# A change to a kernel

A Trainium2 kernel in raw Bass. Each change is traced through the code before it is run; then its result is given, and at the end why.

## The inputs

From the reference program:

~~~python
kernel_name = 'mk_prb_d1_jaxref_r8_5c19c8'
_drawn_inputs = setup_inputs
def setup_inputs(seed: int=0):
    np.random.seed(seed)
    _w = jnp.asarray
    def _L0_attn_setup():
        import jax, jax.numpy as jnp
        import numpy as np
        D_MODEL = 256
        N_HEADS = 16
        HEAD_DIM = D_MODEL // N_HEADS
        B, T = (2, 256)
        key = jax.random.key(seed)
        ks = jax.random.split(key, 9)
        s = 0.02
        x = jax.random.normal(ks[0], (B, T, D_MODEL), dtype=jnp.float32)
        Wq = jax.random.normal(ks[1], (N_HEADS, D_MODEL, HEAD_DIM), dtype=jnp.float32) * s
        bq = jax.random.normal(ks[2], (N_HEADS, HEAD_DIM), dtype=jnp.float32) * s
        Wk = jax.random.normal(ks[3], (N_HEADS, D_MODEL, HEAD_DIM), dtype=jnp.float32) * s
        bk = jax.random.normal(ks[4], (N_HEADS, HEAD_DIM), dtype=jnp.float32) * s
        Wv = jax.random.normal(ks[5], (N_HEADS, D_MODEL, HEAD_DIM), dtype=jnp.float32) * s
        bv = jax.random.normal(ks[6], (N_HEADS, HEAD_DIM), dtype=jnp.float32) * s
        Wo = jax.random.normal(ks[7], (D_MODEL, D_MODEL), dtype=jnp.float32) * s
        bo = jax.random.normal(ks[8], (D_MODEL,), dtype=jnp.float32) * s
        return {'x': x, 'Wq': Wq, 'bq': bq, 'Wk': Wk, 'bk': bk, 'Wv': Wv, 'bv': bv, 'Wo': Wo, 'bo': bo}
    _L0_attn_in = _L0_attn_setup()
    def _L0_ffn_setup():
        import jax, jax.numpy as jnp
        import numpy as np
        NUM_EXPERTS = 8
        TOP_K = 2
        HIDDEN = 256
        INTER = 256
        SWIGLU_LIMIT = 7.0
        BATCH, SEQ = (4, 256)
        key = jax.random.key(seed)
        k0, k1, k2, k3, k4 = jax.random.split(key, 5)
        x = jax.random.normal(k0, (BATCH, SEQ, HIDDEN), jnp.float32)
        Wr = jax.random.normal(k1, (HIDDEN, NUM_EXPERTS), jnp.float32) * 0.02
        Wg = jax.random.normal(k2, (NUM_EXPERTS, HIDDEN, INTER), jnp.float32) * 0.02
        Wu = jax.random.normal(k3, (NUM_EXPERTS, HIDDEN, INTER), jnp.float32) * 0.02
        Wd = jax.random.normal(k4, (NUM_EXPERTS, INTER, HIDDEN), jnp.float32) * 0.02
        return {'hidden_states': x, 'Wr': Wr, 'Wg': Wg, 'Wu': Wu, 'Wd': Wd}
    _L0_ffn_in = _L0_ffn_setup()
    _d = {'L0_attn_x': _L0_attn_in['x'], 'L0_attn_Wq': _L0_attn_in['Wq'], 'L0_attn_bq': _L0_attn_in['bq'], 'L0_attn_Wk': _L0_attn_in['Wk'], 'L0_attn_bk': _L0_attn_in['bk'], 'L0_attn_Wv': _L0_attn_in['Wv'], 'L0_attn_bv': _L0_attn_in['bv'], 'L0_attn_Wo': _L0_attn_in['Wo'], 'L0_attn_bo': _L0_attn_in['bo'], 'L0_ffn_Wr': _L0_ffn_in['Wr'], 'L0_ffn_Wg': _L0_ffn_in['Wg'], 'L0_ffn_Wu': _L0_ffn_in['Wu'], 'L0_ffn_Wd': _L0_ffn_in['Wd']}
    _x0 = _d['L0_attn_x']
    _d['L0_attn_x'] = jax.random.normal(jax.random.fold_in(jax.random.key(seed), 1), (2, 1024, 256), dtype=_x0.dtype)
    del _x0
    return _d
def setup_inputs(seed=0):
    import zlib
    import numpy as np
    out = dict(_drawn_inputs(seed))
    spreads = {}
    factors = {'L0_attn_Wq': 8.0,
     'L0_attn_bq': 8.0,
     'L0_attn_Wk': 8.0,
     'L0_attn_bk': 64.0,
     'L0_attn_Wv': 6.421,
     'L0_attn_bv': 8.0,
     'L0_attn_Wo': 5.035,
     'L0_attn_bo': 9.348,
     'L0_ffn_Wr': 5.46,
     'L0_ffn_Wg': 4.738,
     'L0_ffn_Wu': 4.684,
     'L0_ffn_Wd': 4.687}
    for name, (base, spread) in spreads.items():
        noise = np.random.default_rng([zlib.crc32(name.encode()), seed]).standard_normal(out[name].shape)
        drawn = base * np.exp(spread * noise) if base else spread * noise
        out[name] = jnp.asarray(drawn.astype(out[name].dtype))
    for name, factor in factors.items():
        out[name] = (out[name] * factor).astype(out[name].dtype)
    return out
~~~

## The kernel

This version passes the check below. Parts that the changes do not touch are left out, as marked.

~~~python
from contextlib import ExitStack
import concourse.bass as bass
import numpy as np
from concourse import mybir
F32 = mybir.dt.float32
BF16 = mybir.dt.bfloat16
I32 = mybir.dt.int32
U32 = mybir.dt.uint32
ALU = mybir.AluOpType
ACT = mybir.ActivationFunctionType
AX = mybir.AxisListType
P = 128
B, T, D = 2, 1024, 256
H, HD = 16, 16
E, F = 8, 256
N = B * T
NT = N // P
TB = T // P
DC = D // P
EPS = 1e-5
SCALE = HD ** -0.5
LIMIT = 7.0
NEG = -3.0e38
BANK = 512
UH = 4
G = H // UH
UNITS = B * G
PARTS = 3
Q_PARTS = (0, 1, 2, 0, 1, 0)
K_PARTS = (0, 0, 0, 1, 1, 2)
MAXROW = HD * len(Q_PARTS)
KROWS = MAXROW + PARTS
SLOTS = 3
VW = HD + 1
VROW = H * VW + 32 - VW
STEPS = [(c, j) for c in range(T // BANK) for j in range((c + 1) * BANK // P)]
NS = len(STEPS)
CHUNKS = [(h, i, s) for h in range(UH) for i in range(TB) for s in range(i * P // BANK + 1)]
NCH = len(CHUNKS)
CH_PER_STEP = 5
QKS = B * 2 * (H * HD // P) * (T // BANK)
MAX_TILES = 2 * N // P + E - 1
PAD = 4 * N
CONSTS = 6
EXPERTS_FROM, EXPERTS_TO = 21, 74
def step_span(n):
    c, j = STEPS[n]
    t0 = max(P * j, BANK * c)
    return t0, BANK * (c + 1) - t0
def diagonal(n):
    c, j = STEPS[n]
    return P * j >= BANK * c
DIAG = [sum(diagonal(m) for m in range(n)) for n in range(NS + 1)]
def qk_tile(k):
    return k // 8, k // 4 % 2, k // 2 % 2, k % 2
def make_plan():
    plan = [("ln", 0), ("ln", 1)] + [("xnt", q, c) for q in range(2) for c in range(DC)]
    for k in range(4):
        plan += [("qk", k), ("qk_lo", k)]
    plan += [("store", 0), ("store", 1), ("load", 0), ("ln", 2), ("ln", 3)]
    fill = [[("qk", 4), ("qk_lo", 4)], [("v", 0)], [("v", 1)], [("qk", 5), ("qk_lo", 5), ("store", 2)], [("v", 2)], [("v", 3)],
            [("qk", 6), ("qk_lo", 6)], [("v", 4)], [("v", 5)], [("qk", 7), ("qk_lo", 7), ("store", 3), ("load", 1)],
            [("v", 6)], [("v", 7)], [("xnt", 2, 0)], [("xnt", 2, 1)], [("xnt", 3, 0)], [("xnt", 3, 1)]]
    fill += [[("v", t)] for t in range(TB, NT)] + [[("top",)]]
    m = 0
    for f, items in enumerate(fill):
        plan += items
        upto = max(0, (f - 5)) * NCH // (len(fill) - 6)
        plan += [("nat", 0, i) for i in range(m, upto)]
        m = max(m, upto)
    plan += [("negate", 0), ("load", 2), ("neg", 0), ("route",), ("place",)]
    beside = {g: [[], [], [], [], []] for g in range(NS * UNITS + 1)}
    for k in range(8):
        beside[k][0] += [("qk", 8 + k)]
        beside[k][1] += [("qk_lo", 8 + k)]
        if k % 2:
            beside[k][2] += [("store", 4 + k // 2)]
        beside[k][3] += [("wgu", k)]
        beside[k + 9][3] += [("wd", k)]
    for i in range(NT):
        beside[3 + i * 2 // 3][4] += [("list", i)]
    beside[14][4] += [("list_load",)]
    beside[17][4] += [("token",)]
    beside[18][4] += [("gather", 0), ("gather", 1)]
    project_at = [G * NS + 1 + t // 2 for t in range(TB)]
    free = [g for g in range(EXPERTS_FROM, EXPERTS_TO) if g not in project_at[2:]]
    steps = [free[i * len(free) // MAX_TILES] for i in range(MAX_TILES)]
    beside[steps[0] - 1][4] += [("moe_x", 0)]
    for i, g in enumerate(steps):
        beside[g][0] += [("moe_gu", i)]
        beside[g][1] += [("moe_hid", i)]
        beside[g][2] += [("moe_h", i)]
        if i + 1 < MAX_TILES:
            beside[g][3] += [("moe_x", i + 1)]
        if i + 2 < MAX_TILES:
            beside[g][4] += [("gather", i + 2)]
        beside[g][4] += [("moe_y", i), ("scatter", i)]
    for t, g in enumerate(project_at):
        q = (2 if t < 2 else 0) + t % 2
        beside[g][q] += [("proj_t", t)]
        beside[g][q + 1] += [("proj", t)]
    z_from = EXPERTS_TO + 2
    for t in range(NT):
        beside[z_from + t][1] += [("z_load", t)]
        beside[z_from + t + 3][2] += [("sum", t)]
        if t < TB:
            beside[z_from + t + 3][3] += [("out", t)]
    for g in range(NS * UNITS):
        u, n = divmod(g, NS)
        chunks = [("nat", u + 1, m) for m in range(CH_PER_STEP * n, min(CH_PER_STEP * (n + 1), NCH))]
        if u + 1 == UNITS:
            chunks = []
        half = (u, 0) if n == 5 else (u - 1, 1) if n == 1 and u else None
        for q in range(UH + 1):
            plan += [("s", g, q)] if q < UH else [("pv", g - 1)] if g else []
            plan += chunks[q:q + 1]
            if chunks[q:q + 1] and chunks[q][2] == NCH - 1:
                plan += [("negate", u + 1)]
            if q == 1 and half:
                plan += [("norm", *half)]
            plan += beside[g][q]
            if q == 0 and n == NS - 2 and u + 1 < UNITS:
                plan += [("neg", u + 1)]
            if q == 0 and n == 0 and u and u + 2 < UNITS:
                plan += [("load", u + 2)]
            if g and n in (4, 0) and q == UH:
                plan += [("y_copy", (g - 1) // NS, 0 if n == 4 else 1)]
            if q == 0 and half:
                plan += [("y_t", *half)]
    last = UNITS - 1
    plan += [("pv", NS * UNITS - 1), ("y_copy", last, 1), ("y_t", last, 1), ("norm", last, 1)]
    plan += [("proj_t", TB)]
# ... lines 133 to 135 left out
PLAN = make_plan()
def bank_of(stage):
    kind = stage[0]
    if kind in ("xnt",):
        return stage[2] % 2
    if kind in ("qk", "v"):
        return stage[1] % 2
    if kind in ("route", "neg", "y_t", "moe_x", "moe_h", "moe_y", "proj_t"):
        return 0
    if kind in ("moe_gu", "proj"):
        return 1
    return None
FILLS = [[st for st in PLAN if bank_of(st) == bank] for bank in range(2)]
FILL_AT = {st: (bank, n) for bank in range(2) for n, st in enumerate(FILLS[bank])}
def build(nc, x_d, wqk_d, wvr_d, bqk_d, bv_d, wo_d, bo_d, wgu_d, wd_d, out_d):
    with ExitStack() as ctx:
        def sb(name, shape, dt=F32):
            return ctx.enter_context(nc.sbuf_tensor(name, shape, dt))
        def sem(name):
            return ctx.enter_context(nc.semaphore(name))
        xn_d = nc.dram_tensor("xn_rows", [N, D], F32).ap()
        qk_d = nc.dram_tensor("qk_parts", [2, PARTS, H, HD, N], BF16).ap()
        slot_d = nc.dram_tensor("slot_values", [MAX_TILES * P, 1], I32).ap()
        z_d = nc.dram_tensor("expert_rows", [2 * N, D], F32).ap()
        x = sb("x", [P, NT, D])
        xnt_moe = sb("xnt", [P, DC, N])
        wqk = sb("wqk", [P, 2, DC, H * HD])
# ... lines 163 to 172 left out
        stage = sb("stage", [P, 2, PARTS, T], BF16)
        resid = sb("resid", [P, 2, BANK])
        v = sb("v", [P, NT, VROW])
        packq = sb("packq", [P, SLOTS, UH, T], BF16)
        packk = sb("packk", [P, SLOTS, UH, T], BF16)
# ... lines 178 to 192 left out
        ones = sb("ones", [P, P], BF16)
# ... lines 194 to 199 left out
        top = sb("top", [P, NT, E])
# ... lines 201 to 212 left out
        place = sb("place", [P, NT, E])
# ... lines 214 to 224 left out
        token = sb("token", [P, MAX_TILES], I32)
        wgu = sb("wgu", [P, E * DC * 2 * F])
        wd = xnt_moe[:, :, :].rearrange("p c n -> p (c n)")
        xg = sb("xg", [P, 2, D])
        xgt = sb("xgt", [P, 2, DC, P])
# ... lines 230 to 235 left out
        ps_s = ctx.enter_context(nc.psum_tensor("ps_s", [P, 3, BANK], F32))
        ps_m = ctx.enter_context(nc.psum_tensor("ps_m", [P, 2, BANK], F32))
        ps_y = ctx.enter_context(nc.psum_tensor("ps_y", [P, BANK], F32))
        ps_w = ctx.enter_context(nc.psum_tensor("ps_w", [P, 2, BANK], F32))
        filled = [sem(f"filled{i}") for i in range(2)]
# ... lines 241 to 246 left out
        wd_in = sem("wd_in")
        consts = sem("consts")
        const_step = sem("const_step")
        ln_step = sem("ln_step")
        var_ready = sem("var_ready")
        rstd_ready = sem("rstd_ready")
        xn_ready = sem("xn_ready")
# ... lines 254 to 257 left out
        qk_lo = sem("qk_lo")
# ... lines 259 to 291 left out
        def wait_room(pe, stage):
            bank, n = FILL_AT[stage]
            if n:
                pe.wait_ge(freed[bank], n)
            return bank, filled[bank]
        def wait_filled(eng, stage):
            bank, n = FILL_AT[stage]
            eng.wait_ge(filled[bank], n + 1)
            return bank
        def wait_freed(eng, stage):
            bank, n = FILL_AT[stage]
            eng.wait_ge(freed[bank], n + 1)
        def walk(stages):
            for kind, *args in PLAN:
                if kind in stages:
                    stages[kind](*args)
        PACKS = 2 * len(Q_PARTS)
        def span_rows(q):
            return slice(4 * q, 4 * q + 4)
# ... lines 311 to 313 left out
            def store(w):
                b, grp, op, _ = qk_tile(2 * w)
                sp.wait_ge(qk_hi, 2 * w + 2)
                sp.wait_ge(qk_mid, 2 * w + 2)
                sp.wait_ge(qk_lo, 2 * w + 2)
                for part in range(PARTS):
                    dst = qk_d[op, part, 8 * grp:8 * grp + 8, :, T * b:T * b + T].rearrange("h d t -> (h d) t")
                    sp.dma_start(dst, stage[:, w % 2, part, :]).then_inc(qk_out[w % 2], 16)
# ... lines 322 to 333 left out
            def neg_rows(u):
                wait_freed(sp, ("neg", u))
                for part in range(PARTS):
                    dst = packq[MAXROW + part:MAXROW + part + 1, u % SLOTS, :, :]
                    sp.dma_start(dst.rearrange("o h (i t) -> o (h i) t", t=P),
                                 negt[32 * part:32 * part + 32, :]).then_inc(neg_in[u % SLOTS], 16)
            def load_wgu(e):
                w = E * DC * 2 * F // 8
                sp.dma_start(wgu[:, w * e:w * (e + 1)], wgu_d[:, w * e:w * (e + 1)]).then_inc(wgu_in, 16)
            def load_wd(e):
                w = E * DC * D // 8
                if e == 0:
                    for k in range(QKS - 2, QKS):
                        wait_freed(sp, ("qk", k))
                    for t in range(NT - 2, NT):
                        wait_freed(sp, ("v", t))
                sp.dma_start(wd[:, w * e:w * (e + 1)], wd_d[:, w * e:w * (e + 1)]).then_inc(wd_in, 16)
            def load_list():
                sp.wait_ge(list_out, 16 * 2 * NT)
                sp.dma_start(slots[:, :], slot_d.rearrange("(p i) o -> p (i o)", p=P)).then_inc(list_in, 16)
            def load_z(t):
                if t == 0:
                    for s in range(2):
                        sp.wait_ge(scatter_out[s], 16 * len(range(s, MAX_TILES, 2)))
                    for s in qk_out:
                        sp.wait_ge(s, 16 * PARTS * QKS // 4)
                if t >= 2:
                    sp.wait_ge(summed, t - 1)
                sp.dma_start(z[:, t % 2, :, :],
                             z_d[2 * P * t:2 * P * (t + 1), :].rearrange("(p k) d -> p k d", k=2)).then_inc(z_in[t % 2], 16)
            def store_out(t):
                if t < TB:
                    sp.wait_ge(summed, t + 1)
                else:
                    wait_freed(sp, ("proj", t))
                sp.dma_start(out_d[P * t:P * (t + 1), :], x[:, t, :]).then_inc(out_done, 16)
            def store_xn(q):
                sp.wait_ge(xn_ready, 4 * (q + 1))
                sp.dma_start(xn_d[P * 4 * q:P * 4 * (q + 1), :].rearrange("(t p) d -> p t d", p=P),
                             xn[:, span_rows(q), :]).then_inc(xn_out, 16)
# ... lines 374 to 382 left out
        def _(pool):
            steps = [0]
            def chain(ins):
                ins.then_inc(const_step, 1)
                steps[0] += 1
                pool.wait_ge(const_step, steps[0])
            def inverse_deviation(q):
                pool.wait_ge(var_ready, q + 1)
                pool.tensor_tensor(rstd[:, span_rows(q)], vareps[:, span_rows(q)], neghalf[:, :], ALU.pow)\
                    .then_inc(rstd_ready, 1)
# ... lines 393 to 395 left out
            chain(pool.affine_select(out=ident[:, :], in_=ident[:, :], compare_op=ALU.not_equal, fill=1.0, base=0,
                                     pattern=[[-1, P]], channel_multiplier=1))
            pool.tensor_copy(identb[:, :], ident[:, :]).then_inc(consts, 1)
            inverse_deviation(0)
            chain(pool.memset(maskrow[:, :], 0.0))
            pool.affine_select(out=maskrow[:, BANK - P:], in_=maskrow[:, BANK - P:], compare_op=ALU.is_ge, fill=NEG,
                               base=0, pattern=[[-1, P]], channel_multiplier=1).then_inc(consts, 1)
            inverse_deviation(1)
            chain(pool.memset(lower[:, :], 0.0))
            pool.affine_select(out=lower[:, :], in_=lower[:, :], compare_op=ALU.is_ge, fill=1.0, base=0,
                               pattern=[[-1, P]], channel_multiplier=1).then_inc(consts, 1)
            inverse_deviation(2)
            pool.memset(one8[:, :], 1.0)
# ... lines 409 to 412 left out
            pool.iota(iota_t[:, :], pattern=[[1, MAX_TILES]], base=0, channel_multiplier=0,
                      allow_small_or_imprecise_dtypes=True)
            pool.iota(slot_val[:, :, :], pattern=[[2 * P, NT], [1, 2]], base=0, channel_multiplier=2).then_inc(consts, 1)
            chain(pool.memset(v[:, :, :], 1.0))
            chain(pool.memset(packq[MAXROW:KROWS, :, :, :], 0.0))
            chain(pool.memset(packk[MAXROW:KROWS, :, :, :], 1.0))
            pool.memset(ones[:, :], 1.0).then_inc(consts, 1)
            def place_tokens(i):
                if i == 0:
                    pool.wait_ge(pos_ready, 1)
                    pool.wait_ge(list_init, 16)
                for k in range(2):
                    pool.indirect_dma_start(out=slot_d, out_offset=bass.IndirectOffsetOnAxis(ap=pos[:, k, i:i + 1], axis=0),
                                            in_=slot_val[:, i, k:k + 1], in_offset=None).then_inc(list_out, 16)
            def gather(i):
                if i == 0:
                    pool.wait_ge(token_ready, 1)
                    pool.wait_ge(xn_out, 16 * 4)
                if i >= 2:
                    wait_filled(pool, ("moe_x", i - 2))
                pool.indirect_dma_start(out=xg[:, i % 2, :], out_offset=None, in_=xn_d,
                                        in_offset=bass.IndirectOffsetOnAxis(ap=token[:, i:i + 1], axis=0))\
                    .then_inc(gather_in[i % 2], 16)
            def scatter(i):
                wait_freed(pool, ("moe_y", i))
                pool.indirect_dma_start(out=z_d, out_offset=bass.IndirectOffsetOnAxis(ap=slots[:, i:i + 1], axis=0),
                                        in_=yo[:, i % 2, :], in_offset=None, bounds_check=2 * N - 1, oob_is_err=False)\
                    .then_inc(scatter_out[i % 2], 16)
            def mask(g, h):
                u, n = divmod(g, NS)
                if h == UH - 1 and diagonal(n):
                    pool.wait_ge(probs_ready, UH * (g + 1))
                    cols = probs[:, g % 2, :, 0:P]
                    pool.affine_select(out=cols, in_=cols, compare_op=ALU.is_ge, fill=0.0, base=0,
                                       pattern=[[0, UH], [1, P]], channel_multiplier=-1).then_inc(probs_masked, 1)
            def zero_rows(u):
                if u >= SLOTS:
                    pool.wait_ge(scores_ready, UH * NS * (u - SLOTS + 1))
                    pool.wait_ge(probs_masked, DIAG[NS] * (u - 2))
                    pool.memset(packq[MAXROW:KROWS, u % SLOTS, :, :], 0.0).then_inc(maxrow_zero, 1)
                    pool.wait_ge(maxrow_zero, u - SLOTS + 1)
# ... lines 454 to 456 left out
            def copy_xnt(q, c):
                bank = wait_filled(act, ("xnt", q, c))
                act.copy(xnt_moe[:, c, 4 * P * q:4 * P * (q + 1)], ps_w[:, bank, :]).then_inc(freed[bank], 1)
            def qk_hi_part(k):
                _, grp, op, n = qk_tile(k)
                w = k // 2
                if k == 0:
                    act.wait_ge(wqk_in, 32)
                bank = wait_filled(act, ("qk", k))
                if w >= 2:
                    act.wait_ge(qk_out[w % 2], 16 * PARTS * (w // 2))
                act.activation(stage[:, w % 2, 0, BANK * n:BANK * (n + 1)], ps_w[:, bank, :], ACT.Identity,
                               bias=bqk[:, op, grp:grp + 1], scale=1.0).then_inc(qk_hi, 1)
            def qk_mid_part(k):
                wait_freed(act, ("qk", k))
                act.copy(stage[:, k // 2 % 2, 1, BANK * (k % 2):BANK * (k % 2 + 1)], resid[:, k % 2, :]).then_inc(qk_mid, 1)
            def gates():
                act.wait_ge(gate_logit, 1)
                act.activation(eg[:, :], dl[:, :], ACT.Exp).then_inc(gate_exp, 1)
            def exps(g, h):
                _, width = step_span(g % NS)
                k = UH * g + h
                act.wait_ge(scores_ready, k + 1)
                if g == 0 and h == 0:
                    act.wait_ge(xn_out, 16 * 4)
                if g >= 2 and h == 0:
                    act.wait_ge(pv_done, g - 1)
                act.activation(probs[:, g % 2, h, 0:width], ps_s[:, k % 3, 0:width], ACT.Exp, scale=SCALE)\
                   .then_inc(probs_ready, 1)
            def copy_y(u, c):
                act.wait_ge(pv_done, NS * u + (4 if c == 0 else NS))
                if 2 * u + c:
                    wait_filled(act, ("y_t", *divmod(2 * u + c - 1, 2)))
                act.copy(yraw[:, :], ps_y[:, :]).then_inc(y_raw, 1)
            def copy_yt(t):
                bank = wait_filled(act, ("proj_t", t))
                if t >= 2:
                    wait_filled(act, ("proj", t - 2))
                act.copy(yt[:, t % 2, :, :], ps_w[:, bank, 0:D].rearrange("p (a t) -> p a t", a=DC)).then_inc(freed[bank], 1)
            def copy_xgt(i):
                bank = wait_filled(act, ("moe_x", i))
                if i >= 2:
                    wait_filled(act, ("moe_gu", i - 2))
                act.copy(xgt[:, i % 2, :, :], ps_w[:, bank, 0:D].rearrange("p (c t) -> p c t", c=DC)).then_inc(freed[bank], 1)
            def silu_gate(i):
                bank = wait_filled(act, ("moe_gu", i))
                if i >= 2:
                    wait_freed(act, ("moe_gu", i - 2))
                act.activation(tanh[:, i % 2, :], ps_w[:, bank, 0:F], ACT.Tanh, scale=0.5).then_inc(tanh_ready, 1)
            def copy_hidt(i):
                bank = wait_filled(act, ("moe_h", i))
                if i >= 2:
                    wait_filled(act, ("moe_y", i - 2))
                act.copy(hidt[:, i % 2, :, :], ps_w[:, bank, 0:F].rearrange("p (c t) -> p c t", c=DC)).then_inc(freed[bank], 1)
            def copy_yo(i):
                bank = wait_filled(act, ("moe_y", i))
                if i >= 2:
                    act.wait_ge(scatter_out[i % 2], 16 * (i // 2))
                act.mul(yo[:, i % 2, :], ps_w[:, bank, 0:D], 0.5).then_inc(freed[bank], 1)
# ... lines 516 to 524 left out
        def _(dve):
            count = {}
            def chain(s, ins):
                ins.then_inc(s, 1)
                count[s.name] = count.get(s.name, 0) + 1
                dve.wait_ge(s, count[s.name])
# ... lines 531 to 543 left out
            def qk_resid_part(k):
                _, grp, op, n = qk_tile(k)
                bank, _ = FILL_AT[("qk", k)]
                dve.wait_ge(qk_hi, k + 1)
                if k >= 2:
                    dve.wait_ge(qk_lo, k - 1)
                dve.scalar_tensor_tensor(resid[:, k % 2, :], ps_w[:, bank, :], bqk[:, op, grp:grp + 1],
                                         stage[:, k // 2 % 2, 0, BANK * n:BANK * (n + 1)], ALU.add, ALU.subtract)\
                   .then_inc(freed[bank], 1)
            def qk_lo_part(k):
                w, n = divmod(k, 2)
                cols = slice(BANK * n, BANK * (n + 1))
                dve.wait_ge(qk_mid, k + 1)
                dve.tensor_tensor(stage[:, w % 2, 2, cols], resid[:, k % 2, :], stage[:, w % 2, 1, cols],
                                  ALU.subtract).then_inc(qk_lo, 1)
            def add_v_bias(t):
                if t == 0:
                    dve.wait_ge(wvr_in, 32)
                    dve.wait_ge(consts, CONSTS)
                bank = wait_filled(dve, ("v", t))
                dst = v[:, t, 0:H * VW].rearrange("p (h w) -> p h w", w=VW)[:, :, 0:HD]
                dve.tensor_tensor(dst, ps_w[:, bank, 0:H * HD].rearrange("p (h w) -> p h w", w=HD),
                                  bv[:, :].rearrange("p (h w) -> p h w", w=HD), ALU.add).then_inc(v_ready, 1)
                dve.tensor_copy(lg[:, t, :], ps_w[:, bank, H * HD:H * HD + E]).then_inc(freed[bank], 1)
            def row_max(u, m):
                h, i, s = CHUNKS[m]
                n = NCH * u + m
                width = min(P * (i + 1) - BANK * s, BANK)
                into = mxa[:, u % 2, h, i:i + 1] if s == 0 else mxb[:, u % 2, h, i - TB // 2:i - TB // 2 + 1]
                dve.wait_ge(nat_ready, n + 1)
                if s == i * P // BANK:
                    ins = dve.tensor_tensor_reduce(out=ps_m[:, n % 2, 0:width], in0=ps_m[:, n % 2, 0:width],
                                                   in1=maskrow[:, BANK - width:], scale=1.0, scalar=NEG,
# ... lines 577 to 580 left out
            def negate_max(u):
                dve.wait_ge(max_done, NCH * (u + 1))
                m = mxa[:, u % 2, :, :]
                chain(neg_step, dve.tensor_tensor(m[:, :, TB // 2:], m[:, :, TB // 2:], mxb[:, u % 2, :, :], ALU.max))
                if u:
                    wait_filled(dve, ("neg", u - 1))
                chain(neg_step, dve.tensor_scalar(negm[:, 0, :, :], m, -1.0, None, ALU.mult))
                chain(neg_step, dve.scalar_tensor_tensor(negr[:, :, :], m, -1.0, negm[:, 0, :, :], ALU.mult, ALU.subtract))
                chain(neg_step, dve.tensor_copy(negm[:, 1, :, :], negr[:, :, :]))
                dve.tensor_tensor(negm[:, 2, :, :], negr[:, :, :], negm[:, 1, :, :], ALU.subtract).then_inc(neg_cols, 1)
            def copy_neg(u):
                bank = wait_filled(dve, ("neg", u))
                if u:
                    dve.wait_ge(neg_in[(u - 1) % SLOTS], 16 * PARTS * ((u - 1) // SLOTS + 1))
                dve.tensor_copy(negt[0:96, :], ps_w[0:96, bank, 0:P // 2].bitcast(BF16)).then_inc(freed[bank], 1)
            def normalise(u, c):
                bank = wait_filled(dve, ("y_t", u, c))
                part = ps_w[:, bank, :].rearrange("p (t h w) -> p t h w", t=4, h=UH)
                chain(rec_ready, dve.reciprocal(rec[:, :, :], part[:, :, :, HD]))
                g = u % G
                if u == G and c == 0:
                    wait_filled(dve, ("proj_t", TB - 1))
                dst = y[:, 4 * c:4 * c + 4, UH * HD * g:UH * HD * (g + 1)].rearrange("p t (h w) -> p t h w", h=UH)
                dve.tensor_tensor(dst, part[:, :, :, 0:HD], rec[:, :, :].unsqueeze(3).to_broadcast([P, 4, UH, HD]),
                                  ALU.mult).then_inc(freed[bank], 1)
            def add_experts(t):
                dve.wait_ge(z_in[t % 2], 16 * (t // 2 + 1))
                if t < TB:
                    wait_freed(dve, ("proj", t))
                chain(sum_step, dve.scalar_tensor_tensor(x[:, t, :], z[:, t % 2, 0, :], gate[:, t, 0:1], x[:, t, :],
                                                         ALU.mult, ALU.add))
                dve.scalar_tensor_tensor(x[:, t, :], z[:, t % 2, 1, :], gate[:, t, 1:2], x[:, t, :],
                                         ALU.mult, ALU.add).then_inc(summed, 1)
            def add_projection(t):
                bank = wait_filled(dve, ("proj", t))
                if t >= TB:
                    dve.wait_ge(summed, t + 1)
                dve.tensor_tensor(x[:, t, :], ps_w[:, bank, 0:D], x[:, t, :], ALU.add).then_inc(freed[bank], 1)
# ... lines 619 to 667 left out
            def token_of_slot():
                dve.wait_ge(list_in, 16)
                chain(route_step, dve.tensor_scalar(clip[:, :], slots[:, :], float(2 * N - 1), None, ALU.min))
                dve.tensor_scalar(token[:, :], clip[:, :], 1, None, ALU.logical_shift_right).then_inc(token_ready, 1)
            def hidden(i):
                bank, _ = FILL_AT[("moe_gu", i)]
                dve.wait_ge(tanh_ready, i + 1)
                if i >= 2:
                    wait_filled(dve, ("moe_h", i - 2))
                chain(hid_step, dve.scalar_tensor_tensor(tanh[:, i % 2, :], tanh[:, i % 2, :], 1.0, ps_w[:, bank, 0:F],
                                                         ALU.add, ALU.mult))
                dve.scalar_tensor_tensor(hid[:, i % 2, :], tanh[:, i % 2, :], 2 * LIMIT, ps_w[:, bank, F:2 * F],
                                         ALU.min, ALU.mult).then_inc(freed[bank], 1)
            walk({"ln": layernorm, "qk": qk_resid_part, "qk_lo": qk_lo_part, "v": add_v_bias, "nat": row_max,
                  "negate": negate_max, "neg": copy_neg, "norm": normalise, "sum": add_experts, "proj": add_projection,
                  "top": best_two, "place": place_slots, "token": token_of_slot, "moe_hid": hidden})
        @block.tensor
        def _(pe):
            expert = {}
            def transpose_xn(q, c):
                if q == 0 and c == 0:
                    pe.wait_ge(consts, 2)
                bank, full = wait_room(pe, ("xnt", q, c))
                pe.wait_ge(xn_ready, 4 * q + 4)
                for t in range(4):
                    ins = pe.transpose(ps_w[:, bank, P * t:P * (t + 1)], xn[:, 4 * q + t, P * c:P * (c + 1)], ident[:, :])
                ins.then_inc(full, 1)
            def project_qk(k):
                b, grp, op, n = qk_tile(k)
                if k % 8 == 0:
                    pe.wait_ge(wqk_in, 32)
                    for c in range(DC):
                        wait_freed(pe, ("xnt", 2 * b + 1, c))
                bank, full = wait_room(pe, ("qk", k))
                cols = slice(T * b + BANK * n, T * b + BANK * (n + 1))
                for c in range(DC):
                    ins = pe.matmul(ps_w[:, bank, :], wqk[:, op, c, P * grp:P * (grp + 1)], xnt_moe[:, c, cols],
                                    start=c == 0, stop=c == DC - 1)
                ins.then_inc(full, 1)
            def project_v(t):
                if t == 0:
                    pe.wait_ge(wvr_in, 32)
                if t == TB:
                    for c in range(DC):
                        wait_freed(pe, ("xnt", 3, c))
                bank, full = wait_room(pe, ("v", t))
                for c in range(DC):
                    ins = pe.matmul(ps_w[:, bank, 0:H * HD + E], xnt_moe[:, c, P * t:P * (t + 1)], wvr[:, c, :],
                                    start=c == 0, stop=c == DC - 1)
                ins.then_inc(full, 1)
            def route():
                pe.wait_ge(hots_ready, 1)
                bank, full = wait_room(pe, ("route",))
                pe.matmul(ps_w[:, bank, 0:P], lower[:, :], hots[:, :, :], start=True, stop=False, skip_group_check=True)
                for t in range(NT - 1):
# ... lines 723 to 726 left out
                for t in range(NT):
                    ins = pe.matmul(ps_w[:, bank, P:P + E], ones[:, :], hots[:, t, :], start=False, stop=t == NT - 1,
                                    skip_group_check=True)
                ins.then_inc(full, 1)
            def natural(u, m):
                h, i, s = CHUNKS[m]
                n = NCH * u + m
                width = min(P * (i + 1) - BANK * s, BANK)
                if m == 0:
                    pe.wait_ge(consts, CONSTS)
                    pe.wait_ge(pack_in[u % SLOTS], 16 * PACKS * (u // SLOTS + 1))
                    if u >= SLOTS:
                        pe.wait_ge(maxrow_zero, u - SLOTS + 1)
# ... lines 740 to 744 left out
            def transpose_neg(u):
                pe.wait_ge(neg_cols, u + 1)
                bank, full = wait_room(pe, ("neg", u))
                pe.transpose(ps_w[0:96, bank, 0:P // 2].bitcast(BF16), negm[:, :, :, :].rearrange("p a h i -> p (a h i)"),
                             identb[:, :]).then_inc(full, 1)
            def scores(g, h):
                u, n = divmod(g, NS)
                t0, width = step_span(n)
                j = STEPS[n][1]
                k = UH * g + h
                if n == 0 and h == 0:
                    pe.wait_ge(neg_in[u % SLOTS], 16 * PARTS * (u // SLOTS + 1))
                if k >= 3:
                    pe.wait_ge(probs_ready, k - 2)
                pe.matmul(ps_s[:, k % 3, 0:width], packk[0:KROWS, u % SLOTS, h, P * j:P * (j + 1)],
                          packq[0:KROWS, u % SLOTS, h, t0:t0 + width], start=True, stop=True).then_inc(scores_ready, 1)
# ... lines 761 to 778 left out
            def transpose_y(u, c):
                pe.wait_ge(y_raw, 2 * u + c + 1)
                bank, full = wait_room(pe, ("y_t", u, c))
                for t in range(4):
                    ins = pe.transpose(ps_w[:, bank, P * t:P * (t + 1)], yraw[:, P * t:P * (t + 1)], ident[:, :])
                ins.then_inc(full, 1)
            def transpose_heads(t):
                if t % TB == 0:
                    wait_freed(pe, ("y_t", G * (t // TB) + G - 1, 1))
                bank, full = wait_room(pe, ("proj_t", t))
                for c in range(DC):
                    ins = pe.transpose(ps_w[:, bank, P * c:P * (c + 1)], y[:, t % TB, P * c:P * (c + 1)], ident[:, :])
                ins.then_inc(full, 1)
            def project(t):
                if t == 0:
                    pe.wait_ge(wo_in, 32)
                wait_freed(pe, ("proj_t", t))
                bank, full = wait_room(pe, ("proj", t))
                for c in range(DC):
                    ins = pe.matmul(ps_w[:, bank, 0:D], yt[:, t % 2, c, :], wo[:, c, :], start=c == 0, stop=c == DC - 1)
                ins.then_inc(full, 1)
            def transpose_rows(i):
                pe.wait_ge(gather_in[i % 2], 16 * (i // 2 + 1))
                bank, full = wait_room(pe, ("moe_x", i))
                for c in range(DC):
                    ins = pe.transpose(ps_w[:, bank, P * c:P * (c + 1)], xg[:, i % 2, P * c:P * (c + 1)], ident[:, :])
                ins.then_inc(full, 1)
            def gate_up(i):
                if i == 0:
                    pe.wait_ge(eid_ready, 1)
                    pe.wait_ge(wgu_in, 16 * 8)
                    pe.wait_ge(wd_in, 16 * 8)
                expert[i] = pe.value_load(eid[0:1, i:i + 1], min_val=0, max_val=E - 1)
                wait_freed(pe, ("moe_x", i))
                bank, full = wait_room(pe, ("moe_gu", i))
                for c in range(DC):
                    ins = pe.matmul(ps_w[:, bank, :], xgt[:, i % 2, c, :],
                                    wgu[:, bass.ds(expert[i] * (DC * 2 * F) + c * 2 * F, 2 * F)],
                                    start=c == 0, stop=c == DC - 1)
                ins.then_inc(full, 1)
            def transpose_hidden(i):
                wait_freed(pe, ("moe_gu", i))
                bank, full = wait_room(pe, ("moe_h", i))
                for c in range(DC):
                    ins = pe.transpose(ps_w[:, bank, P * c:P * (c + 1)], hid[:, i % 2, P * c:P * (c + 1)], ident[:, :])
                ins.then_inc(full, 1)
            def down(i):
                wait_freed(pe, ("moe_h", i))
                bank, full = wait_room(pe, ("moe_y", i))
                for c in range(DC):
                    ins = pe.matmul(ps_w[:, bank, 0:D], hidt[:, i % 2, c, :],
                                    wd[:, bass.ds(expert[i] * (DC * D) + c * D, D)], start=c == 0, stop=c == DC - 1)
                ins.then_inc(full, 1)
            walk({"xnt": transpose_xn, "qk": project_qk, "v": project_v, "route": route, "nat": natural,
                  "neg": transpose_neg, "s": scores, "pv": weigh_v, "y_t": transpose_y, "proj_t": transpose_heads,
                  "proj": project, "moe_x": transpose_rows, "moe_gu": gate_up, "moe_h": transpose_hidden,
                  "moe_y": down})
_SHAPES = {
    "x": (N, D), "wqk": (P, 2, DC, H * HD), "wvr": (P, DC, H * HD + E), "bqk": (P, 2, 2), "bv": (H * HD,),
    "wo": (P, DC, D), "bo": (D,), "wgu": (P, E * DC * 2 * F), "wd": (P, E * DC * D),
}
def kernel(**inputs):
# ... lines 841 to 843 left out
    def chunked(w):
        return w.reshape(-1, P, w.shape[-1]).transpose(1, 0, 2)
    def heads(w):
        return w.transpose(1, 0, 2).reshape(D, H * HD)
    def experts(w):
        return np.stack([chunked(m) for m in w], axis=1).reshape(P, -1)
# ... lines 850 to 862 left out
    args = {k: nc.dram_tensor(f"in_{k}", _SHAPES[k], F32, kind="ExternalInput").ap() for k in _SHAPES}
    out = nc.dram_tensor("out", (N, D), F32, kind="ExternalOutput").ap()
# ... lines 865 to 869 left out
~~~

## The check

Each version is built for the chip and then run in the instruction-level simulator with its race detector on. The run must end, and the outputs must be finite and agree with the reference within bounds. A version can fail by a data race, a semaphore race, a deadlock, NaN or inf, wrong values, a read of memory that it has not written, or a refusal by the build. The simulator fills memory that was never written with NaN and refuses most reads of bytes that still belong to an earlier tile.

## Change 1, to the kernel above

~~~diff
--- before.py
+++ after.py
@@ -37,12 +37,14 @@
 NS = len(STEPS)
 CHUNKS = [(h, i, s) for h in range(UH) for i in range(TB) for s in range(i * P // BANK + 1)]
 NCH = len(CHUNKS)
-CH_PER_STEP = 5
+SPS = UH + 1
 QKS = B * 2 * (H * HD // P) * (T // BANK)
 MAX_TILES = 2 * N // P + E - 1
 PAD = 4 * N
 CONSTS = 6
-EXPERTS_FROM, EXPERTS_TO = 21, 74
+LIST_FROM, LIST_TO = 3 * SPS, 12 * SPS
+EXPERTS_FROM, EXPERTS_TO = 17 * SPS, 86 * SPS
+SUM_FROM = EXPERTS_TO + 8
 def step_span(n):
     c, j = STEPS[n]
     t0 = max(P * j, BANK * c)
@@ -55,78 +57,86 @@
     return k // 8, k // 4 % 2, k // 2 % 2, k % 2
 def make_plan():
     plan = [("ln", 0), ("ln", 1)] + [("xnt", q, c) for q in range(2) for c in range(DC)]
+    def qk(k):
+        return [("qk_first", k), ("qk", k), ("qk_lo", k)]
     for k in range(4):
-        plan += [("qk", k), ("qk_lo", k)]
-    plan += [("store", 0), ("store", 1), ("load", 0), ("ln", 2), ("ln", 3)]
-    fill = [[("qk", 4), ("qk_lo", 4)], [("v", 0)], [("v", 1)], [("qk", 5), ("qk_lo", 5), ("store", 2)], [("v", 2)], [("v", 3)],
-            [("qk", 6), ("qk_lo", 6)], [("v", 4)], [("v", 5)], [("qk", 7), ("qk_lo", 7), ("store", 3), ("load", 1)],
-            [("v", 6)], [("v", 7)], [("xnt", 2, 0)], [("xnt", 2, 1)], [("xnt", 3, 0)], [("xnt", 3, 1)]]
-    fill += [[("v", t)] for t in range(TB, NT)] + [[("top",)]]
-    m = 0
-    for f, items in enumerate(fill):
-        plan += items
-        upto = max(0, (f - 5)) * NCH // (len(fill) - 6)
-        plan += [("nat", 0, i) for i in range(m, upto)]
-        m = max(m, upto)
-    plan += [("negate", 0), ("load", 2), ("neg", 0), ("route",), ("place",)]
-    beside = {g: [[], [], [], [], []] for g in range(NS * UNITS + 1)}
+        plan += qk(k)
+    plan += [("store", 0), ("store", 1), ("load", 0), ("ln", 2)] + qk(4) + qk(5)
+    plan += [("store", 2), ("ln", 3), ("v", 0), ("v", 1)] + qk(6) + qk(7) + [("store", 3), ("load", 1)]
+    plan += [("xnt", q, c) for q in range(2, 4) for c in range(DC)] + [("v", 2), ("v", 3)]
+    side = [("v", t) for t in range(4, NT)]
+    for m in range(NCH):
+        plan += [("nat", 0, m)]
+        if m % 3 == 2 and side:
+            plan += [side.pop(0)]
+    plan += side + [("negate", 0), ("neg", 0), ("load", 2), ("top",)]
+    last_slot = NS * UNITS * SPS
+    beside = [[] for _ in range(last_slot)]
+    def at(slot, *stages):
+        beside[min(slot, last_slot - 1)].extend(stages)
+    at(1, ("route",))
+    at(2, ("place",))
     for k in range(8):
-        beside[k][0] += [("qk", 8 + k)]
-        beside[k][1] += [("qk_lo", 8 + k)]
+        s = SPS * (k + 1) + 1
+        at(s, ("qk_first", 8 + k))
+        at(s + 1, ("qk", 8 + k))
+        at(s + 2, ("qk_lo", 8 + k))
         if k % 2:
-            beside[k][2] += [("store", 4 + k // 2)]
-        beside[k][3] += [("wgu", k)]
-        beside[k + 9][3] += [("wd", k)]
+            at(s + 3, ("store", 4 + k // 2))
+    for k in range(8):
+        at(SPS * (k + 9), ("wgu", k))
+        at(SPS * (k + 9) + 3, ("wd", k))
     for i in range(NT):
-        beside[3 + i * 2 // 3][4] += [("list", i)]
-    beside[14][4] += [("list_load",)]
-    beside[17][4] += [("token",)]
-    beside[18][4] += [("gather", 0), ("gather", 1)]
-    project_at = [G * NS + 1 + t // 2 for t in range(TB)]
-    free = [g for g in range(EXPERTS_FROM, EXPERTS_TO) if g not in project_at[2:]]
-    steps = [free[i * len(free) // MAX_TILES] for i in range(MAX_TILES)]
-    beside[steps[0] - 1][4] += [("moe_x", 0)]
-    for i, g in enumerate(steps):
-        beside[g][0] += [("moe_gu", i)]
-        beside[g][1] += [("moe_hid", i)]
-        beside[g][2] += [("moe_h", i)]
-        if i + 1 < MAX_TILES:
-            beside[g][3] += [("moe_x", i + 1)]
+        at(LIST_FROM + i * (LIST_TO - LIST_FROM) // NT, ("list", i))
+    at(LIST_TO + 2, ("list_load",))
+    at(LIST_TO + 14, ("token",))
+    at(LIST_TO + 15, ("gather", 0), ("gather", 1))
+    project_from = SPS * (G * NS + 1) + 2
+    for t in range(TB):
+        at(project_from + 2 * t, ("proj_t", t))
+        at(project_from + 2 * t + 1, ("proj", t))
+    free = [s for s in range(EXPERTS_FROM, EXPERTS_TO) if not project_from - 3 < s < project_from + 2 * TB]
+    for i in range(MAX_TILES):
+        s = free[i * len(free) // MAX_TILES]
+        at(s, ("moe_x", i))
         if i + 2 < MAX_TILES:
-            beside[g][4] += [("gather", i + 2)]
-        beside[g][4] += [("moe_y", i), ("scatter", i)]
-    for t, g in enumerate(project_at):
-        q = (2 if t < 2 else 0) + t % 2
-        beside[g][q] += [("proj_t", t)]
-        beside[g][q + 1] += [("proj", t)]
-    z_from = EXPERTS_TO + 2
+            at(s, ("gather", i + 2))
+        at(s + 1, ("moe_gu_first", i))
+        at(s + 2, ("moe_gu", i))
+        at(s + 3, ("moe_hid", i))
+        at(s + 4, ("moe_h", i))
+        at(s + 6, ("moe_y", i), ("scatter", i))
     for t in range(NT):
-        beside[z_from + t][1] += [("z_load", t)]
-        beside[z_from + t + 3][2] += [("sum", t)]
+        at(SUM_FROM + t * (last_slot - SUM_FROM - 12) // NT, ("z_load", t))
+        at(SUM_FROM + t * (last_slot - SUM_FROM - 12) // NT + 9, ("sum", t))
         if t < TB:
-            beside[z_from + t + 3][3] += [("out", t)]
+            at(SUM_FROM + t * (last_slot - SUM_FROM - 12) // NT + 9, ("out", t))
+    naturals = [("nat", u, m) for u in range(1, UNITS) for m in range(NCH)]
+    lead = NS - 2
+    chunk_at = [i * lead * SPS // NCH if i < NCH else SPS * (lead + (i - NCH) // 4) + (i - NCH) % 4
+                for i in range(len(naturals))]
+    chunks = [[] for _ in range(last_slot)]
+    for s, stage in zip(chunk_at, naturals):
+        chunks[s].append(stage)
     for g in range(NS * UNITS):
         u, n = divmod(g, NS)
-        chunks = [("nat", u + 1, m) for m in range(CH_PER_STEP * n, min(CH_PER_STEP * (n + 1), NCH))]
-        if u + 1 == UNITS:
-            chunks = []
         half = (u, 0) if n == 5 else (u - 1, 1) if n == 1 and u else None
-        for q in range(UH + 1):
+        for q in range(SPS):
+            slot = SPS * g + q
             plan += [("s", g, q)] if q < UH else [("pv", g - 1)] if g else []
-            plan += chunks[q:q + 1]
-            if chunks[q:q + 1] and chunks[q][2] == NCH - 1:
-                plan += [("negate", u + 1)]
-            if q == 1 and half:
-                plan += [("norm", *half)]
-            plan += beside[g][q]
+            plan += chunks[slot]
+            for _, unit, m in chunks[slot]:
+                if m == NCH - 1:
+                    plan += [("negate", unit)]
+            if q == 0 and half:
+                plan += [("y_t", *half), ("norm", *half)]
+            plan += beside[slot]
             if q == 0 and n == NS - 2 and u + 1 < UNITS:
                 plan += [("neg", u + 1)]
             if q == 0 and n == 0 and u and u + 2 < UNITS:
                 plan += [("load", u + 2)]
             if g and n in (4, 0) and q == UH:
                 plan += [("y_copy", (g - 1) // NS, 0 if n == 4 else 1)]
-            if q == 0 and half:
-                plan += [("y_t", *half)]
     last = UNITS - 1
     plan += [("pv", NS * UNITS - 1), ("y_copy", last, 1), ("y_t", last, 1), ("norm", last, 1)]
     plan += [("proj_t", TB)]
@@ -247,6 +257,7 @@
         wd_in = sem("wd_in")
         consts = sem("consts")
         const_step = sem("const_step")
+        first_rows = sem("first_rows")
         ln_step = sem("ln_step")
         var_ready = sem("var_ready")
         rstd_ready = sem("rstd_ready")
@@ -413,10 +424,9 @@
             pool.iota(iota_t[:, :], pattern=[[1, MAX_TILES]], base=0, channel_multiplier=0,
                       allow_small_or_imprecise_dtypes=True)
             pool.iota(slot_val[:, :, :], pattern=[[2 * P, NT], [1, 2]], base=0, channel_multiplier=2).then_inc(consts, 1)
-            chain(pool.memset(v[:, :, :], 1.0))
-            chain(pool.memset(packq[MAXROW:KROWS, :, :, :], 0.0))
-            chain(pool.memset(packk[MAXROW:KROWS, :, :, :], 1.0))
-            pool.memset(ones[:, :], 1.0).then_inc(consts, 1)
+            chain(pool.memset(ones[:, :], 1.0))
+            chain(pool.memset(packq[MAXROW:KROWS, 1:, :, :], 0.0))
+            pool.memset(packk[MAXROW:KROWS, 1:, :, :], 1.0).then_inc(consts, 1)
             def place_tokens(i):
                 if i == 0:
                     pool.wait_ge(pos_ready, 1)
@@ -559,7 +569,6 @@
             def add_v_bias(t):
                 if t == 0:
                     dve.wait_ge(wvr_in, 32)
-                    dve.wait_ge(consts, CONSTS)
                 bank = wait_filled(dve, ("v", t))
                 dst = v[:, t, 0:H * VW].rearrange("p (h w) -> p h w", w=VW)[:, :, 0:HD]
                 dve.tensor_tensor(dst, ps_w[:, bank, 0:H * HD].rearrange("p (h w) -> p h w", w=HD),
@@ -570,6 +579,8 @@
                 n = NCH * u + m
                 width = min(P * (i + 1) - BANK * s, BANK)
                 into = mxa[:, u % 2, h, i:i + 1] if s == 0 else mxb[:, u % 2, h, i - TB // 2:i - TB // 2 + 1]
+                if n == 0:
+                    dve.wait_ge(consts, 3)
                 dve.wait_ge(nat_ready, n + 1)
                 if s == i * P // BANK:
                     ins = dve.tensor_tensor_reduce(out=ps_m[:, n % 2, 0:width], in0=ps_m[:, n % 2, 0:width],
@@ -678,6 +689,10 @@
                                                          ALU.add, ALU.mult))
                 dve.scalar_tensor_tensor(hid[:, i % 2, :], tanh[:, i % 2, :], 2 * LIMIT, ps_w[:, bank, F:2 * F],
                                          ALU.min, ALU.mult).then_inc(freed[bank], 1)
+            dve.memset(v[:, :, 0:H * VW].rearrange("p t (h w) -> p t h w", w=VW)[:, :, :, HD:VW], 1.0)
+            dve.memset(v[:, :, H * VW:VROW], 1.0)
+            dve.memset(packq[MAXROW:KROWS, 0, :, :], 0.0)
+            dve.memset(packk[MAXROW:KROWS, 0, :, :], 1.0).then_inc(first_rows, 1)
             walk({"ln": layernorm, "qk": qk_resid_part, "qk_lo": qk_lo_part, "v": add_v_bias, "nat": row_max,
                   "negate": negate_max, "neg": copy_neg, "norm": normalise, "sum": add_experts, "proj": add_projection,
                   "top": best_two, "place": place_slots, "token": token_of_slot, "moe_hid": hidden})
@@ -692,18 +707,22 @@
                 for t in range(4):
                     ins = pe.transpose(ps_w[:, bank, P * t:P * (t + 1)], xn[:, 4 * q + t, P * c:P * (c + 1)], ident[:, :])
                 ins.then_inc(full, 1)
-            def project_qk(k):
+            def qk_product(k, c):
                 b, grp, op, n = qk_tile(k)
+                bank, _ = FILL_AT[("qk", k)]
+                cols = slice(T * b + BANK * n, T * b + BANK * (n + 1))
+                return pe.matmul(ps_w[:, bank, :], wqk[:, op, c, P * grp:P * (grp + 1)], xnt_moe[:, c, cols],
+                                 start=c == 0, stop=c == DC - 1)
+            def project_qk_first(k):
+                b = qk_tile(k)[0]
                 if k % 8 == 0:
                     pe.wait_ge(wqk_in, 32)
                     for c in range(DC):
                         wait_freed(pe, ("xnt", 2 * b + 1, c))
-                bank, full = wait_room(pe, ("qk", k))
-                cols = slice(T * b + BANK * n, T * b + BANK * (n + 1))
-                for c in range(DC):
-                    ins = pe.matmul(ps_w[:, bank, :], wqk[:, op, c, P * grp:P * (grp + 1)], xnt_moe[:, c, cols],
-                                    start=c == 0, stop=c == DC - 1)
-                ins.then_inc(full, 1)
+                wait_room(pe, ("qk", k))
+                qk_product(k, 0)
+            def project_qk(k):
+                qk_product(k, 1).then_inc(filled[FILL_AT[("qk", k)][0]], 1)
             def project_v(t):
                 if t == 0:
                     pe.wait_ge(wvr_in, 32)
@@ -733,7 +752,10 @@
                 n = NCH * u + m
                 width = min(P * (i + 1) - BANK * s, BANK)
                 if m == 0:
-                    pe.wait_ge(consts, CONSTS)
+                    if u == 0:
+                        pe.wait_ge(first_rows, 1)
+                    elif u == 1:
+                        pe.wait_ge(consts, CONSTS)
                     pe.wait_ge(pack_in[u % SLOTS], 16 * PACKS * (u // SLOTS + 1))
                     if u >= SLOTS:
                         pe.wait_ge(maxrow_zero, u - SLOTS + 1)
@@ -803,19 +825,22 @@
                 for c in range(DC):
                     ins = pe.transpose(ps_w[:, bank, P * c:P * (c + 1)], xg[:, i % 2, P * c:P * (c + 1)], ident[:, :])
                 ins.then_inc(full, 1)
-            def gate_up(i):
+            def gu_product(i, c):
+                bank, _ = FILL_AT[("moe_gu", i)]
+                return pe.matmul(ps_w[:, bank, :], xgt[:, i % 2, c, :],
+                                 wgu[:, bass.ds(expert[i] * (DC * 2 * F) + c * 2 * F, 2 * F)],
+                                 start=c == 0, stop=c == DC - 1)
+            def gate_up_first(i):
                 if i == 0:
                     pe.wait_ge(eid_ready, 1)
                     pe.wait_ge(wgu_in, 16 * 8)
                     pe.wait_ge(wd_in, 16 * 8)
                 expert[i] = pe.value_load(eid[0:1, i:i + 1], min_val=0, max_val=E - 1)
                 wait_freed(pe, ("moe_x", i))
-                bank, full = wait_room(pe, ("moe_gu", i))
-                for c in range(DC):
-                    ins = pe.matmul(ps_w[:, bank, :], xgt[:, i % 2, c, :],
-                                    wgu[:, bass.ds(expert[i] * (DC * 2 * F) + c * 2 * F, 2 * F)],
-                                    start=c == 0, stop=c == DC - 1)
-                ins.then_inc(full, 1)
+                wait_room(pe, ("moe_gu", i))
+                gu_product(i, 0)
+            def gate_up(i):
+                gu_product(i, 1).then_inc(filled[FILL_AT[("moe_gu", i)][0]], 1)
             def transpose_hidden(i):
                 wait_freed(pe, ("moe_gu", i))
                 bank, full = wait_room(pe, ("moe_h", i))
@@ -829,9 +854,9 @@
                     ins = pe.matmul(ps_w[:, bank, 0:D], hidt[:, i % 2, c, :],
                                     wd[:, bass.ds(expert[i] * (DC * D) + c * D, D)], start=c == 0, stop=c == DC - 1)
                 ins.then_inc(full, 1)
-            walk({"xnt": transpose_xn, "qk": project_qk, "v": project_v, "route": route, "nat": natural,
+            walk({"xnt": transpose_xn, "qk_first": project_qk_first, "qk": project_qk, "v": project_v, "route": route, "nat": natural,
                   "neg": transpose_neg, "s": scores, "pv": weigh_v, "y_t": transpose_y, "proj_t": transpose_heads,
-                  "proj": project, "moe_x": transpose_rows, "moe_gu": gate_up, "moe_h": transpose_hidden,
+                  "proj": project, "moe_x": transpose_rows, "moe_gu_first": gate_up_first, "moe_gu": gate_up, "moe_h": transpose_hidden,
                   "moe_y": down})
 _SHAPES = {
     "x": (N, D), "wqk": (P, 2, DC, H * HD), "wvr": (P, DC, H * HD + E), "bqk": (P, 2, 2), "bv": (H * HD,),
~~~

### Trace

1. The hunks, in order.
- Constants: `CH_PER_STEP` goes; `SPS = UH + 1 = 5`; `LIST_FROM, LIST_TO` = 15, 60; `EXPERTS_FROM, EXPERTS_TO` = 85, 430; `SUM_FROM` = 438.
- `make_plan`: the issue order is rebuilt in slots, with new stages `qk_first` and `moe_gu_first`. This reorders the fills of `ps_w` banks 0 and 1, the `nat` chunks in `ps_m`, and loads, stores, gathers and sums.
- New semaphore `first_rows`.
- Pool: the memset of `v` goes; `ones` moves forward; `packq`/`packk` are set for slots 1 and 2 only.
- `add_v_bias`: `consts` wait removed. `row_max`: `consts >= 3` added.
- Vector: four new memsets, over `v`, `packq` slot 0 and `packk` slot 0.
- PE: qk and gate/up split into two stages; `natural` waits on `first_rows` or `consts`.

2. Do the new memsets cover what the old ones covered? `VW` = 17 and `VROW` = 272+15 = 287. The first writes column 16 of each head, the second columns 272..286, and `add_v_bias` writes columns 0..15. Every column of `v` is written. Slot 0 rows 96..98 of both packs are set by Vector, slots 1 and 2 by Pool. Start partition 96 with three partitions, in SBUF, is an ordinary memset operand. The loads write rows 0..95, if the hidden `load` follows `MAXROW`.

3. Who orders those writes before their readers? For unit 0, PE waits `first_rows >= 1`, incremented by the last of four memsets on one queue; the Trainium skill states that VectorE is strict FIFO. `weigh_v` (partly hidden) takes `v` after `v_ready`, a later increment of the same engine. For unit 1, `pe.wait_ge(consts, CONSTS)` covers slots 1 and 2, and unit 2 follows on PE. The DMA `neg_rows(0)` waits for `freed` of `("neg", 0)`, incremented by Vector after its memsets; `neg_rows(1)` follows unit 1's naturals, hence the Pool memsets. Closed.

4. The count of `consts`: the printed increments are identb, maskrow, lower, slot_val and the final one, five, with lines 393-395 and 409-412 hidden. The old final increment was on `ones`, the new one on `packk`; the number is unchanged, so 6 stays reachable. `row_max` needs `maskrow`, the third increment with the one in the hidden lines 393-395; waiting for 3 is just enough.

5. What else did the removed wait guard? `ones` and `lower` are read by `route` on PE. `route` is in slot 1, and slot 0 holds `("s",0,0)` then `("nat",1,0)`, since `chunk_at[0]` = 0. So PE waits `consts >= 6` before `route`, and `ones` is complete. `place_slots` runs at slot 2 after `route`; if it reads route's `ps_w` it must wait on a PE fill that follows that same wait, which covers `iota_t`, `one8` and `slot_val` too. `best_two` comes earlier, when by the printed waits Vector has only `consts >= 3`. Whether it reads a Pool constant is in left-out lines; the printed lines show no such read. This stays a risk, not a finding.

6. Can another fill enter the bank between `qk_first` and `qk`? Early ones are adjacent. Late ones sit at slots 5(k+1)+1 and +2, so 6/7, 11/12, up to 41/42. `y_t` and `neg` appear at q = 0 only, and these slots are q = 1 and 2; `route` is slot 1; all `v` and `xnt` precede slot 0. Only `list`, scores and naturals lie between, in other banks. The first half waits `wait_room`, and the second has start False and increments `filled`. The count `n` comes from the `qk` entry, and no fill lies between. Closed.

7. The same for gate/up in bank 1. `MAX_TILES` = 39. `free` has 85..244 and 263..429, 327 slots, so tiles are 8 or 9 apart. Stages sit at s, s+1 to s+4 and s+6, and do not overlap the next tile. `proj` is the other bank 1 fill there, at slots 248, 250, ..., 262. A tile at s = 244 has first at 245 and second at 246, before 248. A tile after the window starts at 263 or later. Its `moe_h` and `moe_y` may mix with `proj_t` in bank 0, but those are whole fills in plan order. The last tile is at `free[318]` = 421, with `moe_y` at 427. `expert[i]` is loaded in the first half and used later, as `down` already did.

8. Naturals: `NS` = 12, `NCH` = 4*(4+8) = 48, `UNITS` = 8. Unit 1 runs over slots 0..48, its negate in step 9 and `neg` in step 10. Unit u >= 2 runs from step 10+12(u-2): unit 2 in steps 10..21, with `neg` in step 22; unit 3 in 22..33; unit 7 ends at slot 408, step 81, with `neg` in step 82. `n` stays consecutive, so the `ps_m` and `mxa` parities hold: `negate(0)` has read `mxa[:,0]` before `row_max(2,0)`, and `negate(u)` waits for the fill of neg u-1.

9. Is a pack slot overwritten early? Unit 3 uses slot 0. `load(3)` stands at step 12, after unit 0's scores. `zero_rows(3)` waits scores 48 and `probs_masked` 8 (DIAG[12] = 8), both from steps 0..11. PE reads it at step 22 after `maxrow_zero` and `pack_in`. `load(4)` at step 24 precedes its naturals at step 34. Closed.

10. Prologue cycles: `ln 3` follows `qk 5` on Vector. Pool waits `var_ready` in order, but `consts` 2 is posted before inverse_deviation(1), so PE's first transposes are not held by `ln 3`. `qk 4` needs store 0 out and `qk 6` store 1, both earlier. `v 0` and `v 1` read columns after `xnt` 1 was freed; `v 8` waits for `xnt` 3, which is earlier in the plan.

11. `y_t` at q = 0 of n = 5 or 1 follows `y_copy` at q = 4 of the preceding step; `norm` follows at once. `proj_t 0` at 247 follows `y_t(3,1)` at slot 245. `norm(4,0)` at slot 265 waits for `proj_t 7`, at 261. Gathers for i+2 stand after `moe_x` i. `list_load` at 62 follows the last list at 57, and token at 74 precedes the gathers at 75.

12. Tail: `z_load t` at 438+30t//16, sum nine slots later. SP stops at `z_load 2` for `summed` 1; `sum 0` needs only `z_load 0` and a projection already done, and SP's last `neg` was slot 410, so nothing Vector needs is queued behind it. `z_load 5` precedes `out 0` in slot 447 and waits only for sums fed by earlier loads. `wd` starts at slot 48, after `qk 15` at 42, and waits for its `freed`.

13. Weighing: every printed wait refers to earlier plan work or to the same stage, and the splits keep their banks. The riskiest new access is PE's read of slot 0 rows 96..98, closed by `pe.wait_ge(first_rows, 1)`. What remains is a constant read without a wait inside hidden `best_two`, which would be a data race. A pass is expected.

Verdict before the run: it passes the check (chance of passing: 80 in 100).

### Result

The version passed the check.

## Why change 1 passed

A near version deadlocked:

~~~text
DeadlockException: Deadlock detected!
simulate(): machine quiescent with 15 timeline(s) still parked — deadlock:
  Core 0: ACT waits for PE, PE waits for ACT.
  Core 0: ACT is stuck at I-1083 (Activation, kernel.py:496): scores_ready (Sem139) is 21 and must be >= 22. PE I-4420 (Matmult, kernel.py:783) would add 1, but comes 6 instructions after I-4412, where PE is stuck; 362 more instructions would add to it.
  Core 0: PE is stuck at I-4412 (Matmult, kernel.py:716): freed0 (Sem102) is 20 and must be >= 21. ACT I-1217 (TensorCopy, kernel.py:512) would add 1, but comes 76 instructions after I-1083, where ACT is stuck; 157 more instructions would add to it.
[cut]
~~~

From that version to this one:

~~~diff
--- before.py
+++ after.py
@@ -78,8 +78,8 @@
     at(2, ("place",))
     for k in range(8):
-        s = SPS * (k + 1)
+        s = SPS * (k + 1) + 1
         at(s, ("qk_first", 8 + k))
         at(s + 1, ("qk", 8 + k))
-        at(s + 3, ("qk_lo", 8 + k))
+        at(s + 2, ("qk_lo", 8 + k))
         if k % 2:
             at(s + 3, ("store", 4 + k // 2))
@@ -96,5 +96,5 @@
         at(project_from + 2 * t, ("proj_t", t))
         at(project_from + 2 * t + 1, ("proj", t))
-    free = [s for s in range(EXPERTS_FROM, EXPERTS_TO) if not project_from <= s < project_from + 2 * TB]
+    free = [s for s in range(EXPERTS_FROM, EXPERTS_TO) if not project_from - 3 < s < project_from + 2 * TB]
     for i in range(MAX_TILES):
         s = free[i * len(free) // MAX_TILES]
@@ -129,9 +129,7 @@
                 if m == NCH - 1:
                     plan += [("negate", unit)]
-            if q == 1 and half:
-                plan += [("norm", *half)]
+            if q == 0 and half:
+                plan += [("y_t", *half), ("norm", *half)]
             plan += beside[slot]
-            if q == 0 and half:
-                plan += [("y_t", *half)]
             if q == 0 and n == NS - 2 and u + 1 < UNITS:
                 plan += [("neg", u + 1)]
~~~

The place most likely to break is the split of a bank 0 product into `qk_first` and `qk`. `FILLS` numbers a fill by its `qk` entry, but the wait stands in the first half: `wait_room(pe, ("qk", k))`. A bank 0 fill planned between the halves would be waited for before PE can issue it. That rule comes from the code.

Here `s = SPS * (k + 1) + 1` puts the halves in q = 1 and 2, while `y_t` is emitted at q = 0, ahead of `beside[slot]`.

In the near version `qk_first` 12 sat in slot 25 (g = 5, q = 0), `("y_t", 0, 0)` came after it in that slot, and `qk` 12 in slot 26. Earlier bank 0 fills: 4 xnt, 4 qk, 8 v, neg, route, then qk 8 and 10, 20 in all. `y_t` is the 21st, so `qk_first` 12 needs freed0 >= 21: the message's 20 against 21.

PE had issued the score of g = 5, h = 0, the 21st; ACT waits for 22. The message offers a later ACT copy as the next increment; by the code the missing one is Vector's `normalise(0, 0)`, whose transpose PE had not issued. Either moving the product or moving `y_t` ahead would separate this pair; each alone is not run.

On a chip. No chip run of this version is shown, and a pass in the simulator leaves that open.

The trace in hindsight. The forecast was right. Step 6 decided it: slots 6/7 to 41/42 against `y_t` at q = 0.

Step 7, "tiles are 8 or 9 apart": false across the projection window, where tile 19 is at 244 and tile 20 at 270, 26 apart. It also left out Vector's order: `moe_hid` of tile 19 is at 247, before `proj` 0 at 248.

Step 12, "`z_load 5` precedes `out 0`": false; both are in 447, but `out` 0 is appended first. Harmless.

Step 13, "every printed wait refers to earlier plan work or to the same stage": false; `z_load` 2 at 441 waits for `sum` 0 at 447.

Steps 4, 5 and 9 rested partly on left-out lines. The pass settles, in the simulator, step 5's doubt about `best_two`.

To carry over. When one PSUM fill is split into two planned stages, check that no other fill of that bank lies between them on the issuing engine, because the room wait in the first half counts every fill numbered before the second.
